# Two-layer graph network: edge-kernel convolution, then graph attention with feed-forward blocks

A Trainium2 kernel in raw Bass, and a series of changes to it. Each change is traced through the code, then its result is given.

The kernel runs one instruction stream per engine over NB = 5 blocks of NJ = 5 chunks, with 125 partitions of nodes or edges per tile. DMA queues load node rows and gather edge rows; the tensor engine transposes and multiplies into the PSUM tensors T, C and V; the scalar engine evacuates, squares and exponentiates; the vector engine does reductions, scans and the segment softmax. The tensor, scalar and vector engines number their turns with `Uses` counters, and pairs of semaphores such as t_ready and t_done pass PSUM banks back and forth. A boot section prepares constants, spreads segment-end rows through V and transposes root_bd, ordered by boot_dma, boot_pool, boot_dve and boot_pe.

## The inputs

The reference program's inputs, by name, type and shape:

~~~text
x: float32 [100000, 32]
src: int32 [50000]
dst: int32 [50000]
edge_attr_2: float32 [50000, 2]
L0_gnn_weight: float32 [9, 32, 32]
L0_gnn_root_w: float32 [32, 32]
L0_gnn_root_b: float32 [32]
L1_gnn_W_gat: float32 [32, 256]
L1_gnn_att_src: float32 [8, 32]
L1_gnn_att_dst: float32 [8, 32]
L1_gnn_bias_gat: float32 [32]
L1_gnn_w1: float32 [32, 128]
L1_gnn_b1: float32 [128]
L1_gnn_w2: float32 [128, 32]
L1_gnn_b2: float32 [32]
L1_gnn_g1: float32 [32]
L1_gnn_be1: float32 [32]
L1_gnn_g2: float32 [32]
L1_gnn_be2: float32 [32]
~~~

## The kernel

This version passes the check below. Parts that the changes do not touch are left out, as marked.

~~~python
import concourse.bass as bass
from concourse import mybir
from concourse.alu_op_type import AluOpType as ALU
from contextlib import ExitStack
F32 = mybir.dt.float32
I32 = mybir.dt.int32
ACT = mybir.ActivationFunctionType
AX = mybir.AxisListType
N, E, F, H, HID, KS = 100000, 50000, 32, 8, 128, 9
P = 125
TN = N // P
NB, NJ, CE = 5, 5, 16
SE = NJ * CE
TE = NB * SE
NC = NB * NJ
CN = TN // NC
W = CE * F
G = CE // 4
GF = 4 * F
WT = G * P
EPS = 1e-5
SLOPE = 0.2
DMAS = 16 * CE
N_BOOT = 6 * 4 + 2 + 2 + 2 + 3
UNITS = {"C": 4, "B": 3, "D": 3}
FIRST = {"C": 0, "B": 20, "D": 35}
OUT_DONE = [NB * 32 + 16 * NB * sum(j < n for n in UNITS.values()) for j in range(NJ)]
CREDIT = 4
class Uses:
    def __init__(self, depth=1):
        self.depth, self.base, self.n = depth, 0, 0
    def next(self):
        self.at = self.base + self.n
        self.room = self.at + CREDIT - min(self.n, self.depth - 1)
        bank = self.n % self.depth
        self.n += 1
        return self.at, bank
    def loop(self, b, per):
        self.first = self.base + self.n
        self.base, self.n = self.first + b * per, 0
    def end(self, times, per):
        assert self.n == per, (self.n, per)
        self.base, self.n = self.first + times * per, 0
    def restart(self):
        self.base, self.n = self.base + self.n, 0
DIFF_T = (0, 3, 0, 3, 0)
NORMED = (2, 0)
HE = (0, 3, 4, 0, 3)
def waves(name, before):
    out = []
    for w in range(NJ if name else 2):
        wave = {}
        for part, lag in (("n3", 2), ("n2", 1), ("n1", 0), ("e2", 1), ("e1", 0)):
            back = w < lag
            phase, j = (before, w - lag + NJ) if back else (name, w - lag)
            if phase and (phase != "C" if part[0] == "e" else j < UNITS[phase]):
                wave[part] = (phase, j, back)
        out.append(wave)
    return out
PER = {name: dict(t=3 * n + (name != "C") * NJ * (3 if name == "B" else 2), c=3 * n + (name != "C") * NJ * 2, f=4 * n,
                  n=3 * n + (name != "C") * NJ, steps=4 * n + {"C": 2 * NJ, "B": 3 * NJ, "D": 3 * NJ + 1}[name])
       for name, n in UNITS.items()}
LOADED = [NB * 16 * (1 + sum(j < n for n in UNITS.values())) for j in range(NJ)]
def gnn_program(nc, x, src, dst, edge_attr, w0, root_w, root_b, w_gat, att_src, att_dst, bias_gat,
                w1, b1, w2, b2, g1, be1, g2, be2, out):
    x1_table = nc.dram_tensor("x1_table", [N + E, F], F32, kind="Internal").ap()
    x1_plain = nc.dram_tensor("x1_plain", [P, TN * F], F32, kind="Internal").ap()
    x1_dst = nc.dram_tensor("x1_dst", [NC, P, W], F32, kind="Internal").ap()
    base_dst = nc.dram_tensor("base_dst", [NC, P, W], F32, kind="Internal").ap()
# ... lines 70 to 74 left out
    with ExitStack() as ctx:
        sb = lambda name, shape, dt=F32: ctx.enter_context(nc.sbuf_tensor(name, shape, dt))
        ps = lambda name: ctx.enter_context(nc.psum_tensor(name, [128, 512], F32))
        sem = lambda name: ctx.enter_context(nc.semaphore(name))
        region1 = sb("region1", [128, TE * F])
        region2 = sb("region2", [128, TE * F])
        msgs = region1
        beta = region1[:, 0:H * TE]
        self_logit = region1[:, H * TE:2 * H * TE]
        denom = region1[:, 2 * H * TE:3 * H * TE]
        masked = region1[:, 3 * H * TE:4 * H * TE]
        weighted = region1[:, 3 * H * TE:3 * H * TE + 2048]
        basis = region2[:, 0:TE * KS]
        products = region2[:, TE * KS:TE * KS + 2 * KS * GF]
        w0_bd = region2[:, 5904:5904 + KS * GF]
        attr = region1[:, 0:800]
        hats = region1[:, 800:3200]
        row_f = region1[0:33, 3200:3200 + 2 * NB * P]
        row_s = region1[0:1, 4500:4500 + 2 * NB * P]
        whole = region1[0:33, 5800:5800 + NB * P]
        row_i = region1[0:1, 6500:6500 + 2 * NB * P].bitcast(I32)
        dst_i = region1[:, 7800:7800 + TE].bitcast(I32)
        dst_f = region1[:, 8200:8200 + TE]
        att = region1[:, 8600:8600 + 2 * H * F].rearrange("p (k c) -> p k c", k=2)
# ... lines 99 to 132 left out
        flat = nodes[0:H, :, :].rearrange("p j w -> p (j w)")
        s_ends, s_in, s_carry = flat[:, 0:1 + 2 * NB * P], (flat[:, 1280:1280 + NB * P], flat[:, 1920:1920 + NB * P]), \
            (flat[:, 2560:2560 + NB * P], flat[:, 3200:3200 + NB * P])
        T = [ps(f"T{i}") for i in range(2)]
        C = [ps(f"C{i}") for i in range(2)]
        V = [ps(f"V{i}") for i in range(4)]
        VE = [V[0], V[1], C[1], T[1]]
        edges_in = sem("edges_in"); ends_in = sem("ends_in")
        boot_dma = sem("boot_dma"); boot_pool = sem("boot_pool"); boot_dve = sem("boot_dve")
        boot_pe = sem("boot_pe"); boot_act = sem("boot_act")
        ring_dma = [sem(f"ring_dma{j}") for j in range(NJ)]
        index_in = [sem(f"index_in{j}") for j in range(NJ)]
        ring_used = sem("ring_used")
        ring_saved = [sem(f"ring_saved{j}") for j in range(NJ)]
        ring_filled = sem("ring_filled")
        nodes_in = [sem(f"nodes_in{j}") for j in range(NJ)]
        nodes_ready = sem("nodes_ready")
        rows_kept = sem("rows_kept")
        base_ready = sem("base_ready")
        rows_used = sem("rows_used")
        nodes_out = [sem(f"nodes_out{j}") for j in range(NJ)]
        spare_zero = sem("spare_zero")
        t_ready = sem("t_ready"); t_done = sem("t_done")
        c_ready = sem("c_ready"); c_done = sem("c_done")
        v_ready = sem("v_ready"); v_done = sem("v_done")
        f_ready = sem("f_ready"); f_done = sem("f_done")
        sq_ready = sem("sq_ready"); var_ready = sem("var_ready"); std_ready = sem("std_ready")
        dve_step = sem("dve_step")
        tails_ready = sem("tails_ready"); carry_ready = sem("carry_ready")
        exp_ready = sem("exp_ready")
        cleared = sem("cleared")
        exp_in = sem("exp_in")
        softmax_done = sem("softmax_done")
        sum_ready = sem("sum_ready")
        row_ready = sem("row_ready")
        stage_ready = sem("stage_ready"); msgs_done = sem("msgs_done")
        block = ctx.enter_context(nc.Block())
        unit = lambda t, k: t[0:P, k, :]
        BOOT = 0
        @block.sync
        def _(sp):
            n = [0]
            def load(to, frm, done=None, **kw):
                sp.dma_start(to, frm, **kw).then_inc(done or boot_dma, 16)
                n[0] += done is None
            def index_load(of, b, j, done):
                if done is not None:
                    sp.wait_ge(ring_dma[j], done)
                rows = of.rearrange("(b p j s) -> b p j s", b=NB, p=P, j=NJ)
                sp.dma_start(index[0:P, j, :], rows[b, :, j, :] if isinstance(b, int) else rows[bass.ds(b, 1), :, j, :]).then_inc(index_in[j], 16)
            for j in range(NJ):
                index_load(src, 0, j, None)
            load(dst_i[0:P, :].rearrange("p (b s) -> p b s", b=NB), edge_slots(dst), edges_in)
            load(attr[0:P, :].rearrange("p (b s) -> p b s", b=NB), edge_attr.rearrange("(b p s) a -> p b (s a)", b=NB, p=P), edges_in)
            for j in range(NJ):
                sp.dma_start(nodes[0:P, j, :], x_rows[:, j * 2 * W:(j + 1) * 2 * W]).then_inc(nodes_in[j], 16)
            sp.wait_ge(boot_dve, 1)
            ends = dst.rearrange("(c s) -> s c", s=SE)
            load(row_i[0:1, 0:NB * P], ends[0:1, :], ends_in, allow_slow_non_contiguous=True)
# ... lines 192 to 215 left out
            def a_chunk(b, j, more):
# ... lines 217 to 221 left out
                for to in (x1_rows, x1_plain):
                    sp.dma_start(to[:, bass.ds(c * 2 * W, 2 * W)], nodes[0:P, j, :]).then_inc(nodes_out[j], 16)
                if more:
                    sp.wait_ge(nodes_out[j], (b + 1) * 32)
                    sp.dma_start(nodes[0:P, j, :], x_rows[:, bass.ds((c + NJ) * 2 * W, 2 * W)]).then_inc(nodes_in[j], 16)
            sp.wait_ge(boot_dve, 2)
            with sp.Fori(0, NB - 1) as b:
                for j in range(NJ):
# ... lines 230 to 234 left out
            def node_load(u, i):
                sp.dma_start(nodes[0:P, i, 0:W], x1_plain[:, bass.ds(u * W, W)]).then_inc(nodes_in[i], 16)
            def node_store(u, i, ready):
                sp.wait_ge(nodes_ready, ready)
                sp.dma_start(out_rows[:, bass.ds(u * W, W)], nodes[0:P, i, 0:W]).then_inc(nodes_out[i], 16)
# ... lines 240 to 254 left out
            def base_save(c, j):
                sp.wait_ge(base_ready, c + 1)
                sp.dma_start(base_dst[bass.ds(c, 1), :, :].rearrange("a p w -> (a p) w"), nodes[0:P, j, W:2 * W]).then_inc(ring_saved[j], 16)
# ... lines 258 to 289 left out
            def e_load(c, j):
                sp.dma_start(nodes[0:P, j, 0:W], x1_dst[bass.ds(c, 1), :, :].rearrange("a p w -> (a p) w")).then_inc(nodes_in[j], 16)
                sp.dma_start(nodes[0:P, j, W:2 * W], base_dst[bass.ds(c, 1), :, :].rearrange("a p w -> (a p) w")).then_inc(nodes_in[j], 16)
# ... lines 293 to 305 left out
        def _(pool):
# ... lines 307 to 323 left out
            def gather_phase(table, rows, phase, used, saved=False):
                with pool.Fori(0, NB) as b:
                    for j in range(NJ):
                        pool.wait_ge(index_in[j], 16 * NB * phase + 16 * (b + 1))
                        pool.wait_ge(ring_used, NC * used + b * NJ + j + 1)
                        gather(table, rows, j)
            gather_phase(x, N, 0, 0)
            for j in range(NJ):
                pool.wait_ge(nodes_out[j], NB * 32)
            pool.wait_ge(spare_zero, NC * 16)
            with pool.Fori(0, NB) as b:
                for j in range(NJ):
# ... lines 336 to 343 left out
            def b_block(b):
                for j in range(NJ):
                    pool.wait_ge(index_in[j], 16 * NB + 16 * (b + 1))
                    pool.wait_ge(ring_used, NC + b * NJ + j + 1)
                    if not isinstance(b, int):
                        pool.wait_ge(ring_saved[j], 32 * b)
# ... lines 350 to 353 left out
            with pool.Fori(0, NB) as b:
                for j in range(NJ):
                    pool.wait_ge(index_in[j], 16 * NB * 2 + 16 * (b + 1))
                    pool.wait_ge(ring_used, 2 * NC + b * NJ + j + 1)
                    pool.wait_ge(ring_saved[j], 32 * NB)
                    gather(x1_table, N + E, j)
# ... lines 360 to 362 left out
            with pool.Fori(0, NB) as b:
                for j in range(NJ):
                    pool.wait_ge(ring_filled, NC + b * NJ + j + 1)
                    pool.sem_inc(cleared, 1)
                    for s in range(CE):
# ... lines 368 to 372 left out
        def _(pe):
# ... lines 374 to 376 left out
            def transpose(rows, then=None):
                at, bank = tq.next()
                pe.wait_ge(t_done, tq.room)
                for g in range(G):
                    i = nc.tensor.transpose(T[bank][:, g * P:(g + 1) * P], rows[:, g * GF:(g + 1) * GF], ident[0:P, 0:P])
                    i.then_inc(t_ready, 1) if g == G - 1 else None
                return at
            def product(cols_T, right, n=GF, bias=None, t_at=None, frees=None):
                at, bank = cq.next()
                pe.wait_ge(c_done, cq.room)
# ... lines 387 to 392 left out
                           start=bias is None, stop=True, skip_group_check=True)
                    if g == 0 and frees is not None:
                        i.then_inc(frees, 1)
                i.then_inc(c_ready, 1)
                return at
            pe.wait_ge(boot_pool, 6)
            pe.wait_ge(boot_dve, 2)
            for m in range(2):
                for q, (lo, hi) in enumerate(((0, 4 * P), (4 * P, NB * P))):
                    mm(V[2 * m + q][0:33, 0:hi - lo], ones[0:1, 0:33], row_s[0:1, m * NB * P + lo:m * NB * P + hi],
                       start=True, stop=True).then_inc(boot_pe, 1)
            pe.wait_ge(boot_dma, 16 * N_BOOT)
            nc.tensor.transpose(T[0][:, 0:GF], root_bd[:, :], ident[:, :]).then_inc(boot_pe, 1)
            pe.wait_ge(boot_dve, 4)
            pe.wait_ge(t_done, CREDIT)
            def hidden(nT, quarters=range(4)):
                for t in quarters:
                    at, bank = fq.next()
                    pe.wait_ge(f_done, fq.room)
                    mm(V[4 - fq.depth + bank][:, 0:WT], w1_q[:, t, :], nT, start=True, stop=True).then_inc(f_ready, 1)
            def back(nT):
                at, bank = cq.next()
                pe.wait_ge(c_done, cq.room)
# ... lines 416 to 435 left out
            def values(j, g, pieces):
                for q in pieces:
                    at, bank = vq.next()
                    pe.wait_ge(v_done, vq.room)
                    mm(V[bank][0:P, 0:3 * GF], hT[:, HE[j], g * P:(g + 1) * P], w0_bd[:, q * 3 * GF:(q + 1) * 3 * GF],
                       start=True, stop=True).then_inc(v_ready, 1)
            st_t, st = {}, {}
            def a_wave(jx, jh, jv, b):
                h, old = {}, st_t.get("h0")
                def rows_T(k):
                    if jh is not None:
                        pe.wait_ge(c_done, st[k] + 1 + CREDIT)
                        h[k] = transpose(unit(hrow, k))
                def center_rows(k):
                    if jx is not None:
                        if k == 0:
                            pe.wait_ge(ring_dma[jx], (b + 1) * DMAS)
                        if k == 1:
                            pe.wait_ge(nodes_in[jx], (b + 1) * 16)
                        t = transpose(unit(ring, jx) if k == 0 else nodes[0:P, jx, (k - 1) * W:k * W])
                        return t
                def centred(k, t):
                    if jx is not None:
                        st[k] = product(xT[:, k, :], center[:, :], t_at=t, frees=ring_used if k == 0 else None)
                def dense(k):
                    if jh is not None:
                        to_T(hT[:, k, :], root_bd[:, :], h[k], plus=nodes[0:P + 1, jh, (k - 1) * W:k * W])
                def weigh(g, *pieces):
                    if jv is not None:
                        if g == 0 and pieces[0] == 0:
                            pe.wait_ge(t_done, old + 1 + CREDIT)
                        values(jv, g, pieces)
                rows_T(0); rows_T(1)
                weigh(0, 0)
                t = center_rows(0)
                weigh(0, 1, 2)
                centred(0, t); dense(1)
                weigh(1, 0)
                rows_T(2)
                weigh(1, 1, 2)
                t = center_rows(1)
                weigh(2, 0)
                centred(1, t); dense(2)
                weigh(2, 1)
                t = center_rows(2)
                weigh(2, 2); weigh(3, 0)
                centred(2, t)
                weigh(3, 1, 2)
                if jh is not None:
                    st_t["h0"] = h[0]
            def a_block(b, first, last=False):
                for w in range(2 if last else NJ):
                    a_wave(None if last else w, None if first and w == 0 or last and w == 1 else (w - 1) % NJ,
                           None if first and w < 2 else (w - 2) % NJ, b)
            tq.restart(); cq.restart()
            a_block(0, True)
            tq.restart(); cq.restart(); vq.restart()
            lag_t, lags = tq.base - st_t["h0"], {k: cq.base - at for k, at in st.items()}
            with pe.Fori(0, NB - 1) as b:
                tq.loop(b, 8 * NJ); cq.loop(b, 3 * NJ); vq.loop(b, 12 * NJ)
                st_t["h0"] = tq.base - lag_t; st.update({k: cq.base - lag for k, lag in lags.items()})
                a_block(b + 1, False)
# ... lines 498 to 502 left out
            for half in (0, 1):
                pe.wait_ge((tails_ready, carry_ready)[half], 1)
                for bb in range(NB):
                    at, bank = tq.next()
                    pe.wait_ge(t_done, tq.room)
                    if half == 0:
                        nc.tensor.transpose(T[bank][0:F + 1, 0:P], tails[0:P, bb * (F + 1):(bb + 1) * (F + 1)], ident[0:P, 0:P]).then_inc(t_ready, 1)
                    else:
                        nc.tensor.transpose(T[bank][0:P, 0:F + 1], a_carry[:, bb * P:(bb + 1) * P], ident[0:F + 1, 0:F + 1]).then_inc(t_ready, 1)
            def wave_products(wave, loaded, gathered):
                t = {}
# ... lines 514 to 542 left out
                if "e1" in wave:
                    st["e1"] = product(xT[:, 0, :], center[:, :], t_at=t["e1"], frees=ring_used)
            pe.wait_ge(v_done, 12 * NC + CREDIT)
            loads = [NB * 16] * NJ
            def wave_block(name, before, b):
# ... lines 548 to 570 left out
            for m in (1, 2):
# ... lines 572 to 579 left out
                pe.wait_ge(t_done, tq.room)
                pe.wait_ge(carry_ready, m + 1)
                for i in range(2 * NB):
                    tr = nc.tensor.transpose(T[bank][0:P, i * H:(i + 1) * H], s_carry[i // NB][:, (i % NB) * P:(i % NB + 1) * P], ident[0:H, 0:H])
# ... lines 584 to 588 left out
            def x_rows(j, c):
                pe.wait_ge(stage_ready, c + 1)
                st["x"] = transpose(stage[0:P, :])
            def x_values(j, g):
                if g == 0:
                    pe.wait_ge(t_done, st["x"] + 1 + CREDIT)
                for q in range(2):
                    at, bank = vq.next()
                    pe.wait_ge(v_done, vq.room)
                    mm(VE[bank][0:P, :], hT[:, DIFF_T[j], g * P:(g + 1) * P], gat_bd[:, q * 512:(q + 1) * 512],
                       start=True, stop=True).then_inc(v_ready, 1)
            def e_block(x_block, y_block):
                x, y = x_block is not None, y_block is not None
                if x:
                    x_rows(0, x_block * NJ)
                for j in range(NJ):
                    y2 = y and j > 0
                    if y2:
                        pe.wait_ge(row_ready, y_block * NJ + j)
                        t = transpose(unit(hrow, NORMED[(j - 1) % 2]))
                    if x: x_values(j, 0)
                    if y2:
                        pe.wait_ge(t_done, t + 1 + CREDIT)
                        hidden(xT[:, 2, :], (0, 1))
                    if x: x_values(j, 1)
                    if y2: hidden(xT[:, 2, :], (2, 3))
                    if x: x_values(j, 2)
                    if x and j + 1 < NJ: x_rows(j + 1, x_block * NJ + j + 1)
                    if x: x_values(j, 3)
                    if y2: back(xT[:, 2, :])
                if y:
                    pe.wait_ge(row_ready, y_block * NJ + NJ)
                    t = transpose(unit(hrow, NORMED[(NJ - 1) % 2]))
                    pe.wait_ge(t_done, t + 1 + CREDIT)
                    hidden(xT[:, 2, :])
                if x:
                    at, bank = tq.next()
                    pe.wait_ge(t_done, tq.room)
                    pe.wait_ge(tails_ready, 1 + 2 + x_block + 1)
                    nc.tensor.transpose(T[bank][:, 0:P], tails[0:P, 0:128], ident[0:P, 0:P]).then_inc(t_ready, 1)
                if y:
                    back(xT[:, 2, :])
                if x:
                    at, bank = tq.next()
                    pe.wait_ge(t_done, tq.room)
                    pe.wait_ge(carry_ready, 1 + 2 + x_block + 1)
                    nc.tensor.transpose(T[bank][0:P, 0:128], carry_row[:, :], ident[:, :]).then_inc(t_ready, 1)
            e_block(0, None)
            tq.restart(); cq.restart(); vq.restart(); fq.restart()
            with pe.Fori(0, NB - 1) as b:
                tq.loop(b, 2 * NJ + 2); cq.loop(b, NJ); vq.loop(b, 8 * NJ); fq.loop(b, 4 * NJ)
                e_block(b + 1, b)
                tq.end(NB - 1, 2 * NJ + 2); cq.end(NB - 1, NJ); vq.end(NB - 1, 8 * NJ); fq.end(NB - 1, 4 * NJ)
            e_block(None, NB - 1)
        @block.scalar
        def _(act):
            tq, cq, fq, nq = Uses(2), Uses(2), Uses(4), Uses()
            act.sem_inc(t_done, CREDIT)
            act.sem_inc(f_done, CREDIT)
            act.wait_ge(boot_dve, 4)
            def evac(to, rows=128, width=WT, func=ACT.Copy, **kw):
                at, bank = tq.next()
                act.wait_ge(t_ready, at + 1)
                nc.scalar.activation(to, T[bank][0:rows, 0:width], func, **kw).then_inc(t_done, 1)
            def square(k, rows=None):
                if rows is None:
                    at, bank = cq.next()
                    act.wait_ge(c_ready, at + 1)
                    rows = C[bank][0:P, :]
                nc.scalar.activation(unit(sq, k), rows, ACT.Square).then_inc(sq_ready, 1)
            def root(k):
                at, _ = nq.next()
                act.wait_ge(var_ready, at + 1)
                nc.scalar.activation(unit(std, k), unit(var, k), ACT.Sqrt, scale=1.0 / F, bias=cols[0:P, 3:4]).then_inc(std_ready, 1)
            def hidden(quarters=range(4)):
                for t in quarters:
                    at, bank = fq.next()
                    act.wait_ge(f_ready, at + 1)
                    nc.scalar.activation(hid[:, t, :], V[4 - fq.depth + bank][:, 0:WT], ACT.Relu, bias=cols[:, 0:1]).then_inc(f_done, 1)
            def affine():
                evac(xT[:, 2, :], func=ACT.Identity, scale=cols[:, 1:2], bias=cols[:, 2:3])
            def a_wave(jx, jh):
                x, h = jx is not None, jh is not None
                if h: evac(hT[:, HE[jh], :]); evac(hT[:, 1, :]); root(2)
                if x: evac(xT[:, 0, :]); square(0)
                if h: evac(nodes[0:P, jh, 0:W], rows=P, width=W); evac(hT[:, 2, :])
                if x: root(0); evac(xT[:, 1, :]); square(1)
                if h:
                    evac(nodes[0:P, jh, W:2 * W], rows=P, width=W)
                    act.wait_ge(t_done, tq.at + 1 + CREDIT)
                    act.sem_inc(nodes_ready, 1)
                if x: root(1); evac(xT[:, 2, :]); square(2)
            def a_block(first, last=False):
                for w in range(2 if last else NJ):
                    a_wave(None if last else w, None if first and w == 0 or last and w == 1 else (w - 1) % NJ)
# ... lines 684 to 696 left out
            def wave_block(name, before):
                for wave in waves(name, before):
# ... lines 699 to 710 left out
                    if "e2" in wave:
                        if wave["e2"][0] == "B":
                            evac(nodes[0:P, wave["e2"][1], W:2 * W], rows=P, width=W)
                            act.wait_ge(t_done, tq.at + 1 + CREDIT)
                            act.sem_inc(base_ready, 1)
                        cq.next()
# ... lines 717 to 724 left out
                with act.Fori(0, NB - 1) as b:
                    tq.loop(b, per["t"]); cq.loop(b, per["c"]); fq.loop(b, per["f"]); nq.loop(b, per["n"])
                    wave_block(name, name)
                    tq.end(NB - 1, per["t"]); cq.end(NB - 1, per["c"]); fq.end(NB - 1, per["f"]); nq.end(NB - 1, per["n"])
                before = name
            wave_block(None, "D")
            tq.restart()
            for m in range(2):
                if m == 1:
                    act.wait_ge(exp_in, 1)
                    nc.scalar.activation(beta[0:P, :], beta[0:P, :], ACT.Exp).then_inc(exp_ready, 1)
                    nc.scalar.activation(self_logit[0:P, :], self_logit[0:P, :], ACT.Exp, scale=-1.0).then_inc(exp_ready, 1)
                for k in range(0, 2 * NB, 4):
                    n = min(4, 2 * NB - k) * P
                    evac(s_ends[:, 1 + k * P:1 + k * P + n], rows=H, width=n)
                evac(carry[0:P, 0:2 * NB * H], rows=P, width=2 * NB * H)
            tq.restart(); cq.restart(); tq.depth, cq.depth, fq.depth = 1, 1, 2; fq.restart()
            def x_stage(c):
                nc.scalar.activation(stage[0:P, :], diff[0:P, bass.ds(c * W, W)], ACT.Copy).then_inc(stage_ready, 1)
            def e_block(x_block, y_block):
                x, y = x_block is not None, y_block is not None
                if x:
                    x_stage(x_block * NJ)
                    evac(hT[:, DIFF_T[0], :])
                for j in range(NJ):
                    y2, more = y and j > 0, x and j + 1 < NJ
                    if y2: affine()
                    if more: x_stage(x_block * NJ + j + 1)
                    if y:
                        act.wait_ge(sum_ready, y_block * NJ + j + 1)
                        square(2, unit(hrow, 1))
                    if y2: hidden((0, 1))
                    if y2 and j > 1: root(3)
                    if y: root(2)
                    if y2: hidden((2, 3))
                    if more: evac(hT[:, DIFF_T[j + 1], :])
                    if y2: square(3)
                if y: affine(); hidden(); root(3)
                if x: evac(tails_row[0:F, 1:1 + P], rows=F, width=P)
                if y: square(3)
                if x: evac(carry[0:P, 0:F], rows=P, width=F)
                if y: root(3)
# ... lines 767 to 774 left out
        def _(dve):
            v = nc.vector
            steps = Uses()
            R = NB * P
# ... lines 779 to 781 left out
            def step(i):
                at, _ = steps.next()
                i.then_inc(dve_step, 1)
                dve.wait_ge(dve_step, at + 1)
# ... lines 786 to 789 left out
            v.memset(bias_row[:, :, :], 0.0)
            v.memset(next_i[:, :], -1).then_inc(boot_dve, 1)
            for a, value in ((ones, 1.0), (gat_bd, 0.0), (center, 0.0), (att_bd, 0.0), (src_bd, 0.0),
                             (stage, 0.0), (cont, 0.0), (cont_next, 0.0), (row_cont, 0.0), (row_pass, 0.0),
# ... lines 794 to 802 left out
            dve.wait_ge(ends_in, 64)
            v.tensor_copy(row_s, row_i[0:1, :]).then_inc(boot_dve, 1)
            dve.wait_ge(edges_in, 32)
            u = attr[0:P, :]
# ... lines 807 to 832 left out
            step(v.tensor_copy(on, cont_next[0:P, :]))
            step(v.tensor_tensor(on.rearrange("p (b s) -> p b s", b=NB)[:, :, SE - 1], d[:, :, SE - 1], nxt, ALU.is_equal))
            step(v.tensor_tensor(spare, spare, dst_f[0:P, :], ALU.subtract))
            step(v.tensor_tensor(spare, spare, on, ALU.mult))
            step(v.tensor_tensor(spare, spare, dst_f[0:P, :], ALU.add))
            v.tensor_copy(scatter_to[0:P, :], spare)
            dve.wait_ge(boot_pe, 5)
            for m in range(2):
                v.tensor_copy(row_f[:, m * NB * P:m * NB * P + 4 * P], V[2 * m][0:33, 0:4 * P])
                i = v.tensor_copy(row_f[:, m * NB * P + 4 * P:(m + 1) * NB * P], V[2 * m + 1][0:33, 0:P])
            step(i)
            v.tensor_tensor(row_cont[:, 1:R], row_f[:, 1:R], row_f[:, R:2 * R - 1], ALU.is_equal)
            step(v.tensor_tensor(whole, row_f[:, 0:R], row_f[:, R:2 * R], ALU.is_equal))
            v.tensor_tensor(row_pass[:, 1:R], row_cont[:, 1:R], whole[:, 0:R - 1], ALU.mult)
            v.tensor_tensor(row_pass_back[:, 0:R - 1], row_cont[:, 1:R], whole[:, 1:R], ALU.mult)
            dve.wait_ge(boot_dma, 16 * N_BOOT)
            dve.wait_ge(boot_pe, 6)
            step(v.tensor_copy(root_bd[:, :], T[0][:, 0:GF]))
            v.memset(var[:, :, :], 0.0).then_inc(boot_dve, 2)
            def spread(k):
                at, _ = nq.next()
                dve.wait_ge(sq_ready, at + 1)
                v.tensor_reduce(unit(var, k), slots(unit(sq, k)), AX.X, ALU.add).then_inc(var_ready, 1)
                return at
            def scale_of(k, at):
                dve.wait_ge(std_ready, at + 1)
                step(v.reciprocal(unit(rstd, k), unit(std, k)))
            def bank_ready():
                at, bank = cq.next()
                dve.wait_ge(c_ready, at + 1)
                return at, C[bank][0:P, :]
# ... lines 864 to 873 left out
            def scan_block(rows, b):
                here = bass.ds(b * SE, SE)
                feature = rows[0:P, :].rearrange("p (t f) -> p t f", f=F)
                dve.wait_ge(msgs_done, rq.at + 1 + CREDIT)
                for f in range(F):
                    i = v.tensor_tensor_scan(feature[:, here, f], cont[0:P, here], feature[:, here, f], 0.0, ALU.mult, ALU.add)
# ... lines 880 to 914 left out
            def a_wave(x, cv):
                pending = []
                def products_of(g):
                    rq.next()
                    dve.wait_ge(msgs_done, rq.room)
                    for q in range(3):
                        at, bank = vq.next()
                        dve.wait_ge(v_ready, at + 1)
                        to = (g % 2) * KS * GF + q * 3 * GF
                        v.tensor_tensor(products[0:P, to:to + 3 * GF].rearrange("p (k o) -> p k o", o=F),
                                        V[bank][0:P, 0:3 * GF].rearrange("p (k o) -> p k o", o=F),
                                        basis[0:P, bass.ds((cv * G + g) * 4 * KS + q * 12, 12)].unsqueeze(2).to_broadcast([P, 12, F]),
                                        ALU.mult).then_inc(v_done, 1)
                    pending.append((g, at))
                def sum_of():
                    g, at = pending.pop(0)
                    dve.wait_ge(v_done, at + 1 + CREDIT)
                    v.tensor_reduce(msgs[0:P, bass.ds(cv * W + g * GF, GF)],
                                    products[0:P, (g % 2) * KS * GF:(g % 2 + 1) * KS * GF].rearrange("p (k c) -> p c k", k=KS),
                                    AX.X, ALU.add).then_inc(msgs_done, 1)
                back = cv is not None
                if back: products_of(0)
                if x: at = spread(0)
                if back: products_of(1); sum_of()
                if x: relu_rows(0, at); at = spread(1)
                if back: products_of(2); sum_of()
                if x: relu_rows(1, at)
                if back: products_of(3)
                if x: at = spread(2)
                if back: sum_of()
                if x: relu_rows(2, at)
                if back: sum_of()
            def a_block(b, first, last=False):
                for w in range(2 if last else NJ):
                    a_wave(not last, None if first and w < 2 else b * NJ + w - 2)
                    if first and w == 0:
                        make_weights()
                    if w == 1 and not first:
                        scan_block(msgs, b - 1)
# ... lines 954 to 982 left out
            step(v.reciprocal(degree[0:P, :], degree[0:P, :]))
            def finish_rows(x1_part, to, at, signal, with_be2=False):
                at_c = rows_over_std(3, at)
                if not with_be2:
                    v.tensor_tensor(slots(x1_part), slots(x1_part), be2_b[0:P, :].unsqueeze(1).to_broadcast([P, CE, F]), ALU.add)
                dve.wait_ge(c_done, at_c + 1 + CREDIT)
                step(v.tensor_tensor(slots(unit(hrow, 3)), slots(unit(hrow, 3)), g2_b[0:P, :].unsqueeze(1).to_broadcast([P, CE, F]), ALU.mult))
                v.tensor_tensor(to, x1_part, unit(hrow, 3), ALU.add).then_inc(signal, 1)
            heads_of = lambda a: a[0:P, :].rearrange("p (h t) -> p h t", h=H)
            def logits_dst(c):
# ... lines 993 to 997 left out
                own = heads_of(self_logit)[:, :, now]
                v.tensor_tensor(own, logits[:, 0:H, :], heads_of(beta)[:, :, now], ALU.add).then_inc(c_done, 1)
                dve.wait_ge(c_done, cq.at + 1 + CREDIT)
                step(v.scalar_tensor_tensor(out=own, in0=own, scalar=SLOPE, in1=own, op0=ALU.mult, op1=ALU.max))
# ... lines 1002 to 1040 left out
                    relu_rows(0, spread(0))
                    st["h"] = cq.at
                    if name == "B":
                        kept = ring[0:P, wave["e1"][1], :]
                        v.tensor_tensor(slots(kept), slots(kept), be2_b[0:P, :].unsqueeze(1).to_broadcast([P, CE, F]), ALU.add).then_inc(rows_kept, 1)
            before = None
            for name in "CBD":
                per = PER[name]
                tq.restart(); cq.restart()
                start = tq.base
                for w, wave in enumerate(waves(name, before)):
                    wave_rows(name, 0, w, wave)
                lag = cq.base + cq.n - st.get("h", 0)
                with dve.Fori(0, NB - 1) as b:
                    cq.loop(b, per["c"]); nq.loop(b, per["n"]); steps.loop(b, per["steps"])
                    st["h"] = cq.base - lag
                    for w, wave in enumerate(waves(name, name)):
                        wave_rows(name, b + 1, w, wave)
                    cq.end(NB - 1, per["c"]); nq.end(NB - 1, per["n"]); steps.end(NB - 1, per["steps"])
# ... lines 1060 to 1065 left out
            def to_segments(a):
                for h in range(H):
                    own = heads_of(a)[:, h, ::-1]
                    i = v.tensor_tensor_scan(own, cont_next[0:P, ::-1], own, 0.0, ALU.mult, ALU.max)
                step(i)
            def join(a, op):
                ends = tails[0:P, 0:2 * NB * H].rearrange("p (d b h) -> p d h b", d=2, h=H)
                by = lambda x: x[0:P, :].rearrange("p (h b s) -> p h b s", h=H, b=NB)
                v.tensor_copy(ends[:, 0], by(a)[:, :, :, SE - 1])
                v.tensor_copy(ends[:, 1], by(a)[:, :, :, 0]).then_inc(tails_ready, 1)
                for _ in range(0, 2 * NB, 4):
                    at, _ = tq.next()
                dve.wait_ge(t_done, at + 1 + CREDIT)
                v.tensor_tensor(s_in[0], s_ends[:, 0:R], row_cont[0:H, :], ALU.mult)
                v.memset(s_in[1][:, R - 1:R], 0.0)
                step(v.tensor_tensor(s_in[1][:, 0:R - 1], s_ends[:, R + 2:2 * R + 1], row_cont[0:H, 1:R], ALU.mult))
                v.tensor_tensor_scan(s_carry[0], row_pass[0:H, :], s_in[0], 0.0, ALU.mult, op)
                v.tensor_tensor_scan(s_carry[1][:, ::-1], row_pass_back[0:H, ::-1], s_in[1][:, ::-1], 0.0, ALU.mult, op).then_inc(carry_ready, 1)
                at, _ = tq.next()
                dve.wait_ge(t_done, at + 1 + CREDIT)
                for d, mask in enumerate((head, tail)):
                    step(v.tensor_tensor(by(masked), mask[0:P, :].rearrange("p (b s) -> p b s", b=NB).unsqueeze(1).to_broadcast([P, H, NB, SE]),
                                         carry[0:P, 0:2 * NB * H].rearrange("p (d b h) -> p d h b", d=2, h=H)[:, d].unsqueeze(3).to_broadcast([P, H, NB, SE]),
                                         ALU.mult))
                    step(v.tensor_tensor(a[0:P, :], a[0:P, :], masked[0:P, :], op))
            for j in range(4):
                dve.wait_ge(nodes_out[j], OUT_DONE[j])
                dve.wait_ge(ring_saved[j], NB * 32)
            v.memset(s_ends[:, 0:1], 0.0)
            to_segments(self_logit)
            join(self_logit, ALU.max)
            step(v.tensor_tensor(beta[0:P, :], beta[0:P, :], self_logit[0:P, :], ALU.subtract))
            dve.sem_inc(exp_in, 1)
            dve.wait_ge(exp_ready, 2)
            for h in range(H):
                i = v.tensor_tensor_scan(heads_of(denom)[:, h, :], cont[0:P, :], heads_of(beta)[:, h, :], 0.0, ALU.mult, ALU.add)
            step(i)
            to_segments(denom)
            join(denom, ALU.add)
            step(v.scalar_tensor_tensor(out=denom[0:P, :], in0=self_logit[0:P, :], scalar=1e-16, in1=denom[0:P, :], op0=ALU.add, op1=ALU.add))
            step(v.reciprocal(denom[0:P, :], denom[0:P, :]))
            step(v.tensor_tensor(beta[0:P, :], beta[0:P, :], denom[0:P, :], ALU.mult))
            for a in (tails_row, carry_last):
                i = v.memset(a[:, :], 0.0)
            step(i)
            dve.sem_inc(softmax_done, 1)
            tq.restart(); cq.restart(); vq.restart(); tq.depth, cq.depth = 1, 1; rq.restart()
            def x_products(c, g, pending):
                rq.next()
                dve.wait_ge(msgs_done, rq.room)
                for q in range(2):
                    at, bank = vq.next()
# ... lines 1118 to 1130 left out
            def e_block(x_block, y_block):
# ... lines 1132 to 1145 left out
                def y_finish(j):
# ... lines 1147 to 1149 left out
                    finish_rows(nodes[0:P, j, 0:W], ring[0:P, j, :], spreads["ff"], ring_filled, True)
                    dve.wait_ge(ring_filled, NC + c + 1)
                    dve.sem_inc(rows_used, 1)
                for j in range(NJ):
# ... lines 1154 to 1165 left out
                if x:
                    feature = scan_block(diff, x_block)
                    v.tensor_copy(tails[0:P, 0:F].rearrange("p (a f) -> p a f", a=1),
                                  feature[:, bass.ds(x_block * SE + SE - 1, 1), :]).then_inc(tails_ready, 1)
                if y:
                    y_finish(NJ - 2)
                if x:
# ... lines 1173 to 1176 left out
                    v.tensor_tensor_scan(carry_row[0:F, :], row_pass[0:F, bass.ds(x_block * P, P)], carry_in[0:F, :], carry_last[0:F, 0:1],
                                         ALU.mult, ALU.add).then_inc(carry_ready, 1)
                    at, _ = tq.next()
                if y:
                    spreads["ff"] = spread(3)
                    y_finish(NJ - 1)
                if x:
                    dve.wait_ge(t_done, at + 1 + CREDIT)
                    v.tensor_copy(tails_row[0:F, 0:1], tails_row[0:F, P:P + 1])
                    step(v.tensor_copy(carry_last[0:F, :], carry_row[0:F, P - 1:P]))
            e_block(0, None)
            tq.restart(); cq.restart(); vq.restart(); rq.restart()
            with dve.Fori(0, NB - 1) as b:
                STEPS = 3 + 5 * NJ
                tq.loop(b, 2 * NJ + 2); cq.loop(b, NJ); vq.loop(b, 8 * NJ); nq.loop(b, 2 * NJ); rq.loop(b, 4 * NJ); steps.loop(b, STEPS)
                e_block(b + 1, b)
                tq.end(NB - 1, 2 * NJ + 2); cq.end(NB - 1, NJ); vq.end(NB - 1, 8 * NJ); nq.end(NB - 1, 2 * NJ); rq.end(NB - 1, 4 * NJ)
                steps.end(NB - 1, STEPS)
            e_block(None, NB - 1)
_INS = ["x", "src", "dst", "edge_attr_2", "L0_gnn_weight", "L0_gnn_root_w", "L0_gnn_root_b", "L1_gnn_W_gat",
        "L1_gnn_att_src", "L1_gnn_att_dst", "L1_gnn_bias_gat", "L1_gnn_w1", "L1_gnn_b1", "L1_gnn_w2", "L1_gnn_b2",
        "L1_gnn_g1", "L1_gnn_be1", "L1_gnn_g2", "L1_gnn_be2"]
def kernel(**inputs):
    import numpy as np
    import concourse.bacc as bacc
    from concourse.bass_utils import run_bass_kernel_spmd
    nc = bacc.Bacc("TRN2", target_bir_lowering=False, num_devices=1)
    arrays, args = {}, []
    for name in _INS:
        a = np.ascontiguousarray(inputs[name])
        arrays[f"in_{name}"] = a
        args.append(nc.dram_tensor(f"in_{name}", a.shape, mybir.dt.from_np(a.dtype), kind="ExternalInput").ap())
    out = nc.dram_tensor("out_rows", (N, F), F32, kind="ExternalOutput").ap()
# ... lines 1210 to 1213 left out
~~~

## The check

Each version is built for the chip and then run in the instruction-level simulator with its race detector on. The run must end, and the outputs must be finite and agree with the reference within bounds. A version can fail by a data race (a PSUM bank conflict among them), a semaphore race, a deadlock, NaN or inf, wrong values, a read of memory that it has not written, or a refusal by the build. The simulator fills memory that was never written with NaN and refuses most reads of bytes that still belong to an earlier tile.

## Change 1, to the kernel above

~~~diff
--- before.py
+++ after.py
@@ -402,8 +402,7 @@
                     mm(V[2 * m + q][0:33, 0:hi - lo], ones[0:1, 0:33], row_s[0:1, m * NB * P + lo:m * NB * P + hi],
                        start=True, stop=True).then_inc(boot_pe, 1)
             pe.wait_ge(boot_dma, 16 * N_BOOT)
-            nc.tensor.transpose(T[0][:, 0:GF], root_bd[:, :], ident[:, :]).then_inc(boot_pe, 1)
-            pe.wait_ge(boot_dve, 4)
+            nc.tensor.transpose(V[3][:, 256:256 + GF], root_bd[:, :], ident[:, :]).then_inc(boot_pe, 1)
             pe.wait_ge(t_done, CREDIT)
             def hidden(nT, quarters=range(4)):
                 for t in quarters:
@@ -485,6 +484,8 @@
                     st_t["h0"] = h[0]
             def a_block(b, first, last=False):
                 for w in range(2 if last else NJ):
+                    if first and w == 1:
+                        pe.wait_ge(boot_dve, 4)
                     a_wave(None if last else w, None if first and w == 0 or last and w == 1 else (w - 1) % NJ,
                            None if first and w < 2 else (w - 2) % NJ, b)
             tq.restart(); cq.restart()
@@ -645,7 +646,7 @@
             tq, cq, fq, nq = Uses(2), Uses(2), Uses(4), Uses()
             act.sem_inc(t_done, CREDIT)
             act.sem_inc(f_done, CREDIT)
-            act.wait_ge(boot_dve, 4)
+            act.wait_ge(boot_dve, 2)
             def evac(to, rows=128, width=WT, func=ACT.Copy, **kw):
                 at, bank = tq.next()
                 act.wait_ge(t_ready, at + 1)
@@ -731,8 +732,10 @@
             tq.restart()
             for m in range(2):
                 if m == 1:
-                    act.wait_ge(exp_in, 1)
-                    nc.scalar.activation(beta[0:P, :], beta[0:P, :], ACT.Exp).then_inc(exp_ready, 1)
+                    for k in range(2):
+                        half = beta[0:P, k * H * TE // 2:(k + 1) * H * TE // 2]
+                        act.wait_ge(exp_in, k + 1)
+                        nc.scalar.activation(half, half, ACT.Exp).then_inc(exp_ready, 1)
                     nc.scalar.activation(self_logit[0:P, :], self_logit[0:P, :], ACT.Exp, scale=-1.0).then_inc(exp_ready, 1)
                 for k in range(0, 2 * NB, 4):
                     n = min(4, 2 * NB - k) * P
@@ -839,7 +842,7 @@
             dve.wait_ge(boot_pe, 5)
             for m in range(2):
                 v.tensor_copy(row_f[:, m * NB * P:m * NB * P + 4 * P], V[2 * m][0:33, 0:4 * P])
-                i = v.tensor_copy(row_f[:, m * NB * P + 4 * P:(m + 1) * NB * P], V[2 * m + 1][0:33, 0:P])
+                i = v.tensor_copy(row_f[:, m * NB * P + 4 * P:(m + 1) * NB * P], V[1][0:33, m * 128:m * 128 + P])
             step(i)
             v.tensor_tensor(row_cont[:, 1:R], row_f[:, 1:R], row_f[:, R:2 * R - 1], ALU.is_equal)
             step(v.tensor_tensor(whole, row_f[:, 0:R], row_f[:, R:2 * R], ALU.is_equal))
@@ -847,8 +850,8 @@
             v.tensor_tensor(row_pass_back[:, 0:R - 1], row_cont[:, 1:R], whole[:, 1:R], ALU.mult)
             dve.wait_ge(boot_dma, 16 * N_BOOT)
             dve.wait_ge(boot_pe, 6)
-            step(v.tensor_copy(root_bd[:, :], T[0][:, 0:GF]))
-            v.memset(var[:, :, :], 0.0).then_inc(boot_dve, 2)
+            step(v.tensor_copy(root_bd[:, :], V[3][:, 256:256 + GF]))
+            dve.sem_inc(boot_dve, 2)
             def spread(k):
                 at, _ = nq.next()
                 dve.wait_ge(sq_ready, at + 1)
@@ -1094,14 +1097,16 @@
             v.memset(s_ends[:, 0:1], 0.0)
             to_segments(self_logit)
             join(self_logit, ALU.max)
-            step(v.tensor_tensor(beta[0:P, :], beta[0:P, :], self_logit[0:P, :], ALU.subtract))
-            dve.sem_inc(exp_in, 1)
-            dve.wait_ge(exp_ready, 2)
+            for k in range(2):
+                half = slice(k * H * TE // 2, (k + 1) * H * TE // 2)
+                v.tensor_tensor(beta[0:P, half], beta[0:P, half], self_logit[0:P, half], ALU.subtract).then_inc(exp_in, 1)
             for h in range(H):
+                dve.wait_ge(exp_ready, 1 + h // (H // 2))
                 i = v.tensor_tensor_scan(heads_of(denom)[:, h, :], cont[0:P, :], heads_of(beta)[:, h, :], 0.0, ALU.mult, ALU.add)
             step(i)
             to_segments(denom)
             join(denom, ALU.add)
+            dve.wait_ge(exp_ready, 3)
             step(v.scalar_tensor_tensor(out=denom[0:P, :], in0=self_logit[0:P, :], scalar=1e-16, in1=denom[0:P, :], op0=ALU.add, op1=ALU.add))
             step(v.reciprocal(denom[0:P, :], denom[0:P, :]))
             step(v.tensor_tensor(beta[0:P, :], beta[0:P, :], denom[0:P, :], ALU.mult))
~~~

The change stages the root_bd transpose in V[3], reads the second row_f pieces from V[1], replaces the var memset with a plain increment, moves boot_dve waits, and splits the beta exponential in halves. Two things are to be checked: whether every column of V[1] that the row_f copies read holds the matching boot matmul's output, and whether every var element is written before root reads it.

The tensor engine still sends the short boot matmuls to `V[2 * m + q][0:33, 0:hi - lo]`. With q = 1, lo is 500 and hi is 625, so m = 0 fills V[1] columns 0 to 124 and m = 1 fills V[3] columns 0 to 124. The vector engine now copies `V[1][0:33, m * 128:m * 128 + P]`: columns 0 to 124 for m = 0, columns 128 to 252 for m = 1.

The next matmuls into V after the boot section come from `values`, which needs a jv. In the first block jv is None for w < 2, and w = 1 begins with `pe.wait_ge(boot_dve, 4)`. The last two of those counts come from `dve.sem_inc(boot_dve, 2)`, after the copies. Columns 128 to 252 of V[1] are therefore unwritten when the m = 1 copy reads them.

`spread` writes `unit(var, k)`, 125 partitions by 16 columns, and raises var_ready; `root` waits for it and reads that same slice, so dropping the memset leaves no gap. The boot copy comes first and reads uninitialized PSUM.

Verdict: it reads memory that it has not written, or goes out of bounds.

Result: the version read memory that it had not written, or went out of bounds.

~~~text
RuntimeError: Attempt to read data for psum tensor V1 (id: 6) accessed memory that's uninitialized
~~~

## Change 2, to the kernel above

~~~diff
--- before.py
+++ after.py
@@ -399,11 +399,11 @@
             pe.wait_ge(boot_dve, 2)
             for m in range(2):
                 for q, (lo, hi) in enumerate(((0, 4 * P), (4 * P, NB * P))):
-                    mm(V[2 * m + q][0:33, 0:hi - lo], ones[0:1, 0:33], row_s[0:1, m * NB * P + lo:m * NB * P + hi],
+                    to = V[1][0:33, m * 128:m * 128 + P] if q else V[2 * m][0:33, 0:4 * P]
+                    mm(to, ones[0:1, 0:33], row_s[0:1, m * NB * P + lo:m * NB * P + hi],
                        start=True, stop=True).then_inc(boot_pe, 1)
             pe.wait_ge(boot_dma, 16 * N_BOOT)
-            nc.tensor.transpose(T[0][:, 0:GF], root_bd[:, :], ident[:, :]).then_inc(boot_pe, 1)
-            pe.wait_ge(boot_dve, 4)
+            nc.tensor.transpose(V[3][:, 256:256 + GF], root_bd[:, :], ident[:, :]).then_inc(boot_pe, 1)
             pe.wait_ge(t_done, CREDIT)
             def hidden(nT, quarters=range(4)):
                 for t in quarters:
@@ -485,6 +485,8 @@
                     st_t["h0"] = h[0]
             def a_block(b, first, last=False):
                 for w in range(2 if last else NJ):
+                    if first and w == 1:
+                        pe.wait_ge(boot_dve, 4)
                     a_wave(None if last else w, None if first and w == 0 or last and w == 1 else (w - 1) % NJ,
                            None if first and w < 2 else (w - 2) % NJ, b)
             tq.restart(); cq.restart()
@@ -645,7 +647,7 @@
             tq, cq, fq, nq = Uses(2), Uses(2), Uses(4), Uses()
             act.sem_inc(t_done, CREDIT)
             act.sem_inc(f_done, CREDIT)
-            act.wait_ge(boot_dve, 4)
+            act.wait_ge(boot_dve, 2)
             def evac(to, rows=128, width=WT, func=ACT.Copy, **kw):
                 at, bank = tq.next()
                 act.wait_ge(t_ready, at + 1)
@@ -731,8 +733,10 @@
             tq.restart()
             for m in range(2):
                 if m == 1:
-                    act.wait_ge(exp_in, 1)
-                    nc.scalar.activation(beta[0:P, :], beta[0:P, :], ACT.Exp).then_inc(exp_ready, 1)
+                    for k in range(2):
+                        half = beta[0:P, k * H * TE // 2:(k + 1) * H * TE // 2]
+                        act.wait_ge(exp_in, k + 1)
+                        nc.scalar.activation(half, half, ACT.Exp).then_inc(exp_ready, 1)
                     nc.scalar.activation(self_logit[0:P, :], self_logit[0:P, :], ACT.Exp, scale=-1.0).then_inc(exp_ready, 1)
                 for k in range(0, 2 * NB, 4):
                     n = min(4, 2 * NB - k) * P
@@ -839,7 +843,7 @@
             dve.wait_ge(boot_pe, 5)
             for m in range(2):
                 v.tensor_copy(row_f[:, m * NB * P:m * NB * P + 4 * P], V[2 * m][0:33, 0:4 * P])
-                i = v.tensor_copy(row_f[:, m * NB * P + 4 * P:(m + 1) * NB * P], V[2 * m + 1][0:33, 0:P])
+                i = v.tensor_copy(row_f[:, m * NB * P + 4 * P:(m + 1) * NB * P], V[1][0:33, m * 128:m * 128 + P])
             step(i)
             v.tensor_tensor(row_cont[:, 1:R], row_f[:, 1:R], row_f[:, R:2 * R - 1], ALU.is_equal)
             step(v.tensor_tensor(whole, row_f[:, 0:R], row_f[:, R:2 * R], ALU.is_equal))
@@ -847,7 +851,7 @@
             v.tensor_tensor(row_pass_back[:, 0:R - 1], row_cont[:, 1:R], whole[:, 1:R], ALU.mult)
             dve.wait_ge(boot_dma, 16 * N_BOOT)
             dve.wait_ge(boot_pe, 6)
-            step(v.tensor_copy(root_bd[:, :], T[0][:, 0:GF]))
+            step(v.tensor_copy(root_bd[:, :], V[3][:, 256:256 + GF]))
             v.memset(var[:, :, :], 0.0).then_inc(boot_dve, 2)
             def spread(k):
                 at, _ = nq.next()
@@ -1094,14 +1098,16 @@
             v.memset(s_ends[:, 0:1], 0.0)
             to_segments(self_logit)
             join(self_logit, ALU.max)
-            step(v.tensor_tensor(beta[0:P, :], beta[0:P, :], self_logit[0:P, :], ALU.subtract))
-            dve.sem_inc(exp_in, 1)
-            dve.wait_ge(exp_ready, 2)
+            for k in range(2):
+                half = slice(k * H * TE // 2, (k + 1) * H * TE // 2)
+                v.tensor_tensor(beta[0:P, half], beta[0:P, half], self_logit[0:P, half], ALU.subtract).then_inc(exp_in, 1)
             for h in range(H):
+                dve.wait_ge(exp_ready, 1 + h // (H // 2))
                 i = v.tensor_tensor_scan(heads_of(denom)[:, h, :], cont[0:P, :], heads_of(beta)[:, h, :], 0.0, ALU.mult, ALU.add)
             step(i)
             to_segments(denom)
             join(denom, ALU.add)
+            dve.wait_ge(exp_ready, 3)
             step(v.scalar_tensor_tensor(out=denom[0:P, :], in0=self_logit[0:P, :], scalar=1e-16, in1=denom[0:P, :], op0=ALU.add, op1=ALU.add))
             step(v.reciprocal(denom[0:P, :], denom[0:P, :]))
             step(v.tensor_tensor(beta[0:P, :], beta[0:P, :], denom[0:P, :], ALU.mult))
~~~

The change puts both short boot matmuls in V[1] and the root_bd transpose in V[3], relaxes or moves the boot_dve waits on the scalar and tensor engines, and splits the beta exponential in halves. Two things are to be checked: whether each half of beta is subtracted before its Exp and exponentiated before its scans, and whether the memset of var is ordered before spread writes var.

beta spans 3200 columns, eight heads of 400, so a half is 1600 columns or four heads. Each subtraction raises exp_in by 1, and Exp k stands behind `act.wait_ge(exp_in, k + 1)`. The scans wait for exp_ready 1 on heads 0 to 3 and 2 on heads 4 to 7. This place is ordered.

`v.memset(var[:, :, :], 0.0).then_inc(boot_dve, 2)` takes boot_dve from 2 to 4. Before the change the scalar engine waited for 4 ahead of every activation, so sq_ready could only follow the memset. Now it waits for 2, and the tensor engine waits for 4 only at w == 1.

Wave 0's transpose and centred product precede that wait. `square(0)` can raise sq_ready to 1 from them alone, so `dve.wait_ge(sq_ready, at + 1)` carries no proof that the memset is done. The reduction in `spread` then writes var again. Sharing the vector queue gives no proof either: the Trainium skill's VectorE page says the DRAIN is not a data-visibility fence. The two writes of var race.

Verdict: it fails with a data race.

Result: the version failed with a data race.

~~~text
RaceCondition: Single-core race (core 0)
WRITE(var) without proper synchronization with prior op WRITE(var) which is DVE instruction #64, but this WRITE is only synchronized with DVE instructions through #63.
Prior Instruction I-8792 : DVE Memset out=[dt.float32@var_set:[[64, 128], [1, 64]]] mode=Const constant=0  update:S[boot_dve]+=2
Current Instruction I-8794 : DVE TensorReduce wait:S[sq_ready]>=1 out=[dt.float32@var_set:[[64, 125], [1, 16]]] in=[dt.float32@sq_set:[[2048, 125], [32, 16], [1, 32]]] op=AluOpType.add axis=AxisListType.X  update:S[var_ready]++1
~~~

## Change 3, to the kernel above

~~~diff
--- before.py
+++ after.py
@@ -13,7 +13,6 @@
 SE = NJ * CE
 TE = NB * SE
 NC = NB * NJ
-CN = TN // NC
 W = CE * F
 G = CE // 4
 GF = 4 * F
@@ -86,7 +85,7 @@
         weighted = region1[:, 3 * H * TE:3 * H * TE + 2048]
         basis = region2[:, 0:TE * KS]
         products = region2[:, TE * KS:TE * KS + 2 * KS * GF]
-        w0_bd = region2[:, 5904:5904 + KS * GF]
+        w0_bd = region2[:, TE * KS + 2 * KS * GF:TE * KS + 3 * KS * GF]
         attr = region1[:, 0:800]
         hats = region1[:, 800:3200]
         row_f = region1[0:33, 3200:3200 + 2 * NB * P]
@@ -139,7 +138,7 @@
         VE = [V[0], V[1], C[1], T[1]]
         edges_in = sem("edges_in"); ends_in = sem("ends_in")
         boot_dma = sem("boot_dma"); boot_pool = sem("boot_pool"); boot_dve = sem("boot_dve")
-        boot_pe = sem("boot_pe"); boot_act = sem("boot_act")
+        boot_pe = sem("boot_pe")
         ring_dma = [sem(f"ring_dma{j}") for j in range(NJ)]
         index_in = [sem(f"index_in{j}") for j in range(NJ)]
         ring_used = sem("ring_used")
@@ -156,9 +155,11 @@
         c_ready = sem("c_ready"); c_done = sem("c_done")
         v_ready = sem("v_ready"); v_done = sem("v_done")
         f_ready = sem("f_ready"); f_done = sem("f_done")
-        sq_ready = sem("sq_ready"); var_ready = sem("var_ready"); std_ready = sem("std_ready")
+        sq_ready = sem("sq_ready"); std_ready = sem("std_ready")
+        var_ready = sem("var_ready")
         dve_step = sem("dve_step")
-        tails_ready = sem("tails_ready"); carry_ready = sem("carry_ready")
+        tails_ready = sem("tails_ready")
+        carry_ready = sem("carry_ready")
         exp_ready = sem("exp_ready")
         cleared = sem("cleared")
         exp_in = sem("exp_in")
@@ -485,6 +486,8 @@
                     st_t["h0"] = h[0]
             def a_block(b, first, last=False):
                 for w in range(2 if last else NJ):
+                    if first and w == 1:
+                        pe.wait_ge(boot_dve, 4)
                     a_wave(None if last else w, None if first and w == 0 or last and w == 1 else (w - 1) % NJ,
                            None if first and w < 2 else (w - 2) % NJ, b)
             tq.restart(); cq.restart()
@@ -645,7 +648,7 @@
             tq, cq, fq, nq = Uses(2), Uses(2), Uses(4), Uses()
             act.sem_inc(t_done, CREDIT)
             act.sem_inc(f_done, CREDIT)
-            act.wait_ge(boot_dve, 4)
+            act.wait_ge(boot_dve, 2)
             def evac(to, rows=128, width=WT, func=ACT.Copy, **kw):
                 at, bank = tq.next()
                 act.wait_ge(t_ready, at + 1)
@@ -847,8 +850,8 @@
             v.tensor_tensor(row_pass_back[:, 0:R - 1], row_cont[:, 1:R], whole[:, 1:R], ALU.mult)
             dve.wait_ge(boot_dma, 16 * N_BOOT)
             dve.wait_ge(boot_pe, 6)
-            step(v.tensor_copy(root_bd[:, :], T[0][:, 0:GF]))
-            v.memset(var[:, :, :], 0.0).then_inc(boot_dve, 2)
+            step(v.tensor_copy(root_bd[:, :], V[3][:, 256:256 + GF]))
+            dve.sem_inc(boot_dve, 2)
             def spread(k):
                 at, _ = nq.next()
                 dve.wait_ge(sq_ready, at + 1)
@@ -1047,7 +1050,6 @@
             for name in "CBD":
                 per = PER[name]
                 tq.restart(); cq.restart()
-                start = tq.base
                 for w, wave in enumerate(waves(name, before)):
                     wave_rows(name, 0, w, wave)
                 lag = cq.base + cq.n - st.get("h", 0)
@@ -1094,14 +1096,16 @@
             v.memset(s_ends[:, 0:1], 0.0)
             to_segments(self_logit)
             join(self_logit, ALU.max)
-            step(v.tensor_tensor(beta[0:P, :], beta[0:P, :], self_logit[0:P, :], ALU.subtract))
-            dve.sem_inc(exp_in, 1)
-            dve.wait_ge(exp_ready, 2)
+            for k in range(2):
+                half = slice(k * H * TE // 2, (k + 1) * H * TE // 2)
+                v.tensor_tensor(beta[0:P, half], beta[0:P, half], self_logit[0:P, half], ALU.subtract).then_inc(exp_in, 1)
             for h in range(H):
+                dve.wait_ge(exp_ready, 1 + h // (H // 2))
                 i = v.tensor_tensor_scan(heads_of(denom)[:, h, :], cont[0:P, :], heads_of(beta)[:, h, :], 0.0, ALU.mult, ALU.add)
             step(i)
             to_segments(denom)
             join(denom, ALU.add)
+            dve.wait_ge(exp_ready, 3)
             step(v.scalar_tensor_tensor(out=denom[0:P, :], in0=self_logit[0:P, :], scalar=1e-16, in1=denom[0:P, :], op0=ALU.add, op1=ALU.add))
             step(v.reciprocal(denom[0:P, :], denom[0:P, :]))
             step(v.tensor_tensor(beta[0:P, :], beta[0:P, :], denom[0:P, :], ALU.mult))
@@ -1187,11 +1191,11 @@
             e_block(0, None)
             tq.restart(); cq.restart(); vq.restart(); rq.restart()
             with dve.Fori(0, NB - 1) as b:
-                STEPS = 3 + 5 * NJ
-                tq.loop(b, 2 * NJ + 2); cq.loop(b, NJ); vq.loop(b, 8 * NJ); nq.loop(b, 2 * NJ); rq.loop(b, 4 * NJ); steps.loop(b, STEPS)
+                tq.loop(b, 2 * NJ + 2); cq.loop(b, NJ); vq.loop(b, 8 * NJ); nq.loop(b, 2 * NJ); rq.loop(b, 4 * NJ)
+                steps.loop(b, 3 + 5 * NJ)
                 e_block(b + 1, b)
                 tq.end(NB - 1, 2 * NJ + 2); cq.end(NB - 1, NJ); vq.end(NB - 1, 8 * NJ); nq.end(NB - 1, 2 * NJ); rq.end(NB - 1, 4 * NJ)
-                steps.end(NB - 1, STEPS)
+                steps.end(NB - 1, 3 + 5 * NJ)
             e_block(None, NB - 1)
 _INS = ["x", "src", "dst", "edge_attr_2", "L0_gnn_weight", "L0_gnn_root_w", "L0_gnn_root_b", "L1_gnn_W_gat",
         "L1_gnn_att_src", "L1_gnn_att_dst", "L1_gnn_bias_gat", "L1_gnn_w1", "L1_gnn_b1", "L1_gnn_w2", "L1_gnn_b2",
~~~

The change tidies names and declarations, adds one boot_dve wait and relaxes another, replaces the var memset with an increment, reads root_bd from V[3], and splits the vector engine's beta subtraction and exp_ready waits. Two things are to be checked: whether V[3][:, 256:256 + GF] holds the transposed root_bd when it is copied, and whether the scalar engine's exp_in waits and exp_ready increments match the vector engine's counts.

The diff leaves the tensor engine's boot transpose as `nc.tensor.transpose(T[0][:, 0:GF], root_bd[:, :], ident[:, :])`, while the vector engine now copies `V[3][:, 256:256 + GF]`, columns 256 to 383 on 128 partitions. The only boot write to V[3] is the matmul with m = 1 and q = 1: partitions 0 to 32, columns 0 to 124. Later tensor-engine work stands behind `pe.wait_ge(boot_dve, 4)`, whose last two counts come from `dve.sem_inc(boot_dve, 2)` after this copy. The copied columns hold nothing that was ever written; the transposed root_bd lies unread in T[0].

The scalar engine still has one `act.wait_ge(exp_in, 1)` and one Exp over all 3200 columns of beta, so the second half can be exponentiated before its subtraction. It raises exp_ready twice, once for beta and once for self_logit, so `dve.wait_ge(exp_ready, 3)` could never pass. These are further faults, but the softmax follows the loop over phases C, B and D. The boot copy is met first and reads uninitialized PSUM.

Verdict: it reads memory that it has not written, or goes out of bounds.

Result: the version read memory that it had not written, or went out of bounds.

~~~text
RuntimeError: Attempt to read data for psum tensor V3 (id: 8) accessed memory that's uninitialized
~~~

## Change 4, to the kernel above

~~~diff
--- before.py
+++ after.py
@@ -86,7 +86,7 @@
         weighted = region1[:, 3 * H * TE:3 * H * TE + 2048]
         basis = region2[:, 0:TE * KS]
         products = region2[:, TE * KS:TE * KS + 2 * KS * GF]
-        w0_bd = region2[:, 5904:5904 + KS * GF]
+        w0_bd = region2[:, TE * KS + 2 * KS * GF:TE * KS + 3 * KS * GF]
         attr = region1[:, 0:800]
         hats = region1[:, 800:3200]
         row_f = region1[0:33, 3200:3200 + 2 * NB * P]
@@ -399,11 +399,11 @@
             pe.wait_ge(boot_dve, 2)
             for m in range(2):
                 for q, (lo, hi) in enumerate(((0, 4 * P), (4 * P, NB * P))):
-                    mm(V[2 * m + q][0:33, 0:hi - lo], ones[0:1, 0:33], row_s[0:1, m * NB * P + lo:m * NB * P + hi],
+                    to = V[1][0:33, m * 128:m * 128 + P] if q else V[2 * m][0:33, 0:4 * P]
+                    mm(to, ones[0:1, 0:33], row_s[0:1, m * NB * P + lo:m * NB * P + hi],
                        start=True, stop=True).then_inc(boot_pe, 1)
             pe.wait_ge(boot_dma, 16 * N_BOOT)
-            nc.tensor.transpose(T[0][:, 0:GF], root_bd[:, :], ident[:, :]).then_inc(boot_pe, 1)
-            pe.wait_ge(boot_dve, 4)
+            nc.tensor.transpose(V[3][:, 256:256 + GF], root_bd[:, :], ident[:, :]).then_inc(boot_pe, 1)
             pe.wait_ge(t_done, CREDIT)
             def hidden(nT, quarters=range(4)):
                 for t in quarters:
@@ -485,6 +485,8 @@
                     st_t["h0"] = h[0]
             def a_block(b, first, last=False):
                 for w in range(2 if last else NJ):
+                    if first and w == 1:
+                        pe.wait_ge(boot_dve, 4)
                     a_wave(None if last else w, None if first and w == 0 or last and w == 1 else (w - 1) % NJ,
                            None if first and w < 2 else (w - 2) % NJ, b)
             tq.restart(); cq.restart()
@@ -645,7 +647,7 @@
             tq, cq, fq, nq = Uses(2), Uses(2), Uses(4), Uses()
             act.sem_inc(t_done, CREDIT)
             act.sem_inc(f_done, CREDIT)
-            act.wait_ge(boot_dve, 4)
+            act.wait_ge(boot_dve, 2)
             def evac(to, rows=128, width=WT, func=ACT.Copy, **kw):
                 at, bank = tq.next()
                 act.wait_ge(t_ready, at + 1)
@@ -731,8 +733,10 @@
             tq.restart()
             for m in range(2):
                 if m == 1:
-                    act.wait_ge(exp_in, 1)
-                    nc.scalar.activation(beta[0:P, :], beta[0:P, :], ACT.Exp).then_inc(exp_ready, 1)
+                    for k in range(2):
+                        half = beta[0:P, k * H * TE // 2:(k + 1) * H * TE // 2]
+                        act.wait_ge(exp_in, k + 1)
+                        nc.scalar.activation(half, half, ACT.Exp).then_inc(exp_ready, 1)
                     nc.scalar.activation(self_logit[0:P, :], self_logit[0:P, :], ACT.Exp, scale=-1.0).then_inc(exp_ready, 1)
                 for k in range(0, 2 * NB, 4):
                     n = min(4, 2 * NB - k) * P
@@ -839,7 +843,7 @@
             dve.wait_ge(boot_pe, 5)
             for m in range(2):
                 v.tensor_copy(row_f[:, m * NB * P:m * NB * P + 4 * P], V[2 * m][0:33, 0:4 * P])
-                i = v.tensor_copy(row_f[:, m * NB * P + 4 * P:(m + 1) * NB * P], V[2 * m + 1][0:33, 0:P])
+                i = v.tensor_copy(row_f[:, m * NB * P + 4 * P:(m + 1) * NB * P], V[1][0:33, m * 128:m * 128 + P])
             step(i)
             v.tensor_tensor(row_cont[:, 1:R], row_f[:, 1:R], row_f[:, R:2 * R - 1], ALU.is_equal)
             step(v.tensor_tensor(whole, row_f[:, 0:R], row_f[:, R:2 * R], ALU.is_equal))
@@ -847,8 +851,8 @@
             v.tensor_tensor(row_pass_back[:, 0:R - 1], row_cont[:, 1:R], whole[:, 1:R], ALU.mult)
             dve.wait_ge(boot_dma, 16 * N_BOOT)
             dve.wait_ge(boot_pe, 6)
-            step(v.tensor_copy(root_bd[:, :], T[0][:, 0:GF]))
-            v.memset(var[:, :, :], 0.0).then_inc(boot_dve, 2)
+            step(v.tensor_copy(root_bd[:, :], V[3][:, 256:256 + GF]))
+            dve.sem_inc(boot_dve, 2)
             def spread(k):
                 at, _ = nq.next()
                 dve.wait_ge(sq_ready, at + 1)
@@ -1094,14 +1098,16 @@
             v.memset(s_ends[:, 0:1], 0.0)
             to_segments(self_logit)
             join(self_logit, ALU.max)
-            step(v.tensor_tensor(beta[0:P, :], beta[0:P, :], self_logit[0:P, :], ALU.subtract))
-            dve.sem_inc(exp_in, 1)
-            dve.wait_ge(exp_ready, 2)
+            for k in range(2):
+                half = slice(k * H * TE // 2, (k + 1) * H * TE // 2)
+                v.tensor_tensor(beta[0:P, half], beta[0:P, half], self_logit[0:P, half], ALU.subtract).then_inc(exp_in, 1)
             for h in range(H):
+                dve.wait_ge(exp_ready, 1 + h // (H // 2))
                 i = v.tensor_tensor_scan(heads_of(denom)[:, h, :], cont[0:P, :], heads_of(beta)[:, h, :], 0.0, ALU.mult, ALU.add)
             step(i)
             to_segments(denom)
             join(denom, ALU.add)
+            dve.wait_ge(exp_ready, 3)
             step(v.scalar_tensor_tensor(out=denom[0:P, :], in0=self_logit[0:P, :], scalar=1e-16, in1=denom[0:P, :], op0=ALU.add, op1=ALU.add))
             step(v.reciprocal(denom[0:P, :], denom[0:P, :]))
             step(v.tensor_tensor(beta[0:P, :], beta[0:P, :], denom[0:P, :], ALU.mult))
~~~

The change moves boot results into V[1] and V[3], rewrites the w0_bd offset symbolically, relaxes or moves boot_dve waits, replaces the var memset with an increment, and halves the beta exponential. Two things are to be checked: whether every var element is written by spread before root reads it, and whether exp_in and exp_ready order each half of beta and self_logit between the two engines.

`spread` reduces into `unit(var, k)`, var[0:125, k, :] with 16 columns, and raises var_ready by 1. `root` reads exactly that slice behind `act.wait_ge(var_ready, at + 1)`. In the first phase the vector engine spreads 0, 1, 2 per wave, and the scalar engine runs root(0), root(1) and, one wave later, root(2): the same sequence. Without the memset no earlier write of var needs ordering. boot_dve still reaches 1 + 1 + 2 = 4, and `step` has seen the root_bd copy finish before the last 2.

beta holds eight heads of 400 columns, so each half of 1600 is four heads. Subtraction k raises exp_in, and Exp k waits for k + 1. Scans wait for `1 + h // (H // 2)`: 1 for heads 0 to 3, 2 for heads 4 to 7. The self_logit Exp follows the exp_in 2 wait, after both subtractions have read it, and gives the third count that `dve.wait_ge(exp_ready, 3)` needs.

The boot copies read V[1] columns 0 to 124 and 128 to 252, both filled by the short matmuls. At boot V[3] now holds only the transpose, copied behind `dve.wait_ge(boot_pe, 6)`, so no row_f copy shares its bank. After the boot transpose root_bd is first read by `dense`, which needs a jh: from w = 1, behind the moved `pe.wait_ge(boot_dve, 4)`.

Verdict: it passes the check.

Result: the version passed the check.
